# A change to a kernel

A Trainium2 kernel in raw Bass. Each change is traced through the code before it is run; then its result is given, and at the end why.

## The inputs

From the reference program:

~~~python
kernel_name = 'mk_adaln_d1_jaxref_r8_967b26'
~~~

The reference program's inputs, by name, type and shape:

~~~text
L0_attn_x: float32 [1, 2048, 128]
L0_attn_w_qkv: float32 [384, 128]
L0_attn_w_gated: float32 [128, 128]
L0_attn_w_proj: float32 [128, 128]
L0_attn_gn_weight: float32 [128]
L0_attn_gn_bias: float32 [128]
L0_ffn_weight_q: int8 [128, 128]
L0_ffn_weight_scale: float32 [128]
L0_ffn_bias: float32 [128]
L0_c: float32 [1, 128]
L0_wmod: float32 [128, 768]
~~~

## The kernel

This version passes the check below. Parts that the changes do not touch are left out, as marked.

~~~python
from contextlib import ExitStack
import numpy as np
import concourse.bass as bass
from concourse import mybir
F32 = mybir.dt.float32
BF16 = mybir.dt.bfloat16
I32 = mybir.dt.int32
ALU = mybir.AluOpType
ACT = mybir.ActivationFunctionType
AX = mybir.AxisListType
P = 128
T = 2048
C = 128
H, D = 16, 8
L = 32
NJ = P // L
NG = H // NJ
TILES = T // P
GT = 2
GROUPS = TILES // GT
# ... lines 21 to 33 stand in the diff
    _n += _w
CONSTS = _n
# ... lines 36 to 67 stand in the diff
def build(nc, x, wqkv, wgate, wproj, gnw, gnb, wq8, wscale, fbias, cvec, wmod, consts, out):
    with ExitStack() as ctx:
        def sb(name, shape, dt=F32):
            return ctx.enter_context(nc.sbuf_tensor(name, shape, dt))
        def sem(name):
            return ctx.enter_context(nc.semaphore(name))
        X = sb("X", [P, TILES, C])
        K = sb("K", [P, CONSTS])
        Wqkv = sb("Wqkv", [C, 3 * C])
        Wg = sb("Wg", [C, C])
# ... lines 78 to 83 left out
        const = {k: K[:, a:b] for k, (a, b) in AT.items()}
# ... lines 85 to 103 left out
        st1 = sb("st1", [P, TILES, 6])
        mv1 = sb("mv1", [P, TILES, 2])
        ve1 = sb("ve1", [P, TILES])
        rs1 = sb("rs1", [P, TILES])
        XN = sb("XN", [P, 2, GT, C])
        HT = sb("HT", [C, GROUPS, GW])
        SG = sb("SG", [C, T])
        T1 = sb("T1", [P, 2, 2 * C])
# ... lines 112 to 125 stand in the diff
        gmv = sb("gmv", [C, 2])
        ghead = sb("ghead", [C, 2])
        nmw = sb("nmw", [C, 1])
        WpW = sb("WpW", [C, C])
        WpB = sb("WpB", [C, C])
        WpN = sb("WpN", [C, C])
        WA = sb("WA", [C, C])
# ... lines 133 to 138 left out
        st2 = sb("st2", [P, TILES, 6])
        mv2 = sb("mv2", [P, TILES, 2])
        ve2 = sb("ve2", [P, TILES])
        rs2 = sb("rs2", [P, TILES])
        nb2 = sb("nb2", [P, TILES])
# ... lines 144 to 146 left out
        am = sb("am", [P, TILES])
        xs = sb("xs", [P, TILES])
        rx = sb("rx", [P, TILES])
        U = sb("U", [P, 2, GT, C])
        rbias = sb("rbias", [P, 2])
        XQ = sb("XQ", [C, 2, GW], BF16)
# ... lines 153 to 155 left out
        pH = bank("pH")
        pQ = [bank("pQ0"), bank("pQ1")]
        pR = bank("pR")
        pK = bank("pK")
        pA = [bank("pA0"), bank("pA1")]
        pY = bank("pY")
        pP = [pA[0], pA[1], pY, pH]
        pU = [pR, pK]
        pF = [pQ[0], pQ[1]]
        pT = [pA[0], pA[1]]
        pL = [pY, pH]
        x_loaded = [sem(f"x_loaded{g}") for g in range(GROUPS)]
        consts_loaded = sem("consts_loaded")
        ident_loaded = sem("ident_loaded")
        mod_loaded = sem("mod_loaded")
        mod_rows_loaded = sem("mod_rows_loaded")
        weights_loaded = sem("weights_loaded")
        out_weights_loaded = sem("out_weights_loaded")
        qg_zeroed, vb_zeroed, vx_zeroed = sem("qg_zeroed"), sem("vb_zeroed"), sem("vx_zeroed")
        silu_ready, silu_rows = sem("silu_ready"), sem("silu_rows")
        mod_psum, mcol_ready, mrow_ready = sem("mod_psum"), sem("mcol_ready"), sem("mrow_ready")
# ... lines 177 to 192 stand in the diff
        gate_ready, prep_step, gated_y = sem("gate_ready"), sem("prep_step"), sem("gated_y")
        wa_ready, wb_ready = sem("wa_ready"), sem("wb_ready")
        proj_psum, x2_ready = sem("proj_psum"), sem("x2_ready")
        xb_ready = sem("xb_ready")
        ln2_stats, ln2_mv, ln2_ve, ln2_rstd = sem("ln2_stats"), sem("ln2_mv"), sem("ln2_ve"), sem("ln2_rstd")
        nb2_ready = sem("nb2_ready")
        z_ready, zc_ready, h2_ready = sem("z_ready"), sem("zc_ready"), sem("h2_ready")
        amax_ready, xs_ready, rx_ready = sem("amax_ready"), sem("xs_ready"), sem("rx_ready")
        u_ready, u_psum, xq_ready = sem("u_ready"), sem("u_psum"), sem("xq_ready")
        ffn_psum, out_ready = sem("ffn_psum"), sem("out_ready")
        out_stored = [sem(f"out_stored{b}") for b in range(4)]
        last_stored = sem("last_stored")
# ... lines 205 to 208 left out
        def _(sp):
            def load_x(g):
                sp.dma_start(X[:, GT * g:GT * g + GT, :], x_tiles[:, GT * g:GT * g + GT, :]).then_inc(x_loaded[g], 16)
            load_x(0)
            sp.dma_start(Cc[:], cvec).then_inc(mod_loaded, 16)
            sp.dma_start(Wmod[:, 0:2 * C], wmod[:, 0:2 * C]).then_inc(mod_loaded, 16)
            sp.dma_start(K[:, 0:P], consts[:, 0:P]).then_inc(ident_loaded, 16)
            sp.dma_start(Wqkv[:], wqkv).then_inc(weights_loaded, 16)
            load_x(1)
            sp.dma_start(K[:, P:CONSTS], consts[:, P:CONSTS]).then_inc(consts_loaded, 16)
            sp.dma_start(Wg[:], wgate).then_inc(weights_loaded, 16)
            load_x(2)
            sp.dma_start(Wmod[:, 2 * C:6 * C], wmod[:, 2 * C:6 * C]).then_inc(mod_rows_loaded, 16)
            for g in range(3, GROUPS):
                load_x(g)
            sp.dma_start(Wp[:], wproj).then_inc(out_weights_loaded, 16)
            sp.dma_start(W8[:], wq8).then_inc(out_weights_loaded, 16)
            sp.dma_start(Gn[:, 0:1], gnw).then_inc(out_weights_loaded, 16)
# ... lines 227 to 243 stand in the diff
            for i in range(GT):
                n = GT * (GROUPS - 1) + i
                sp.wait_ge(out_ready, n + 1)
                sp.dma_start(out_tiles[:, n, :], OUT[:, (GROUPS - 1) % 4, i, :]).then_inc(last_stored, 16)
            for b in range(4):
                sp.wait_ge(out_stored[b], 16 * ((GROUPS - 2 - b) // 4 + 1))
            sp.wait_ge(last_stored, 16 * GT)
        @block.gpsimd
        def _(pool):
            pool.memset(expo[:], -0.5)
            pool.memset(rbias[:, 0:1], ROUND)
            pool.memset(rbias[:, 1:2], -ROUND)
            pool.memset(VX[:], 0.0).then_inc(vx_zeroed, 1)
            def ln1_root(g):
                t = slice(GT * g, GT * g + GT)
                pool.wait_ge(ln1_mv, GT * (g + 1))
# ... lines 260 to 265 stand in the diff
                pool.tensor_tensor(rs2[:, t], ve2[:, t], expo[:], ALU.pow).then_inc(ln2_rstd, 1)
            def add_rotations(g):
                for i in range(GT):
# ... lines 269 to 275 stand in the diff
                pool.wait_ge(y_ready, g + 1)
                pool.wait_ge(g_ready, g + 1)
                t = slice(GW * g, GW * g + GW)
                pool.tensor_tensor(SGY[:, t], Y[:, t], SG[:, t], ALU.mult).then_inc(gated_y, 1)
            def gated_weights():
                pool.wait_ge(gate_ready, 2)
                pool.tensor_tensor(gscale[:], Frow[:, 0, :], gate[:, 1, :], ALU.mult).then_inc(prep_step, 1)
                pool.tensor_tensor(WpG[:], Wp[:], gate[:, 0, :], ALU.mult).then_inc(prep_step, 1)
                pool.tensor_tensor(gbias[:], Frow[:, 1, :], gate[:, 1, :], ALU.mult).then_inc(gates_ready, 1)
                pool.wait_ge(prep_step, 1)
                pool.tensor_tensor(wf[:], wf0[:], gscale[:], ALU.mult).then_inc(prep_step, 1)
            def normed_weights():
                pool.wait_ge(prep_step, 2)
                pool.tensor_scalar(WpW[:], WpG[:], Gn[:, 0:1], None, ALU.mult).then_inc(gates_ready, 1)
                pool.tensor_scalar(WpB[:], WpG[:], Gn[:, 1:2], None, ALU.mult).then_inc(gates_ready, 1)
            def split_weights(k):
                part, rest, after = [(0, wf, wf1), (1, wf1, wf2), (2, wf2, None)][k]
                pool.wait_ge(prep_step, 3 + 2 * k)
                ins = pool.tensor_copy(wpart[:, part, :], rest[:])
                if after is None:
                    ins.then_inc(gates_ready, 1)
                else:
                    ins.then_inc(prep_step, 1)
                    pool.wait_ge(prep_step, 4 + 2 * k)
                    pool.tensor_tensor(after[:], rest[:], wpart[:, part, :], ALU.subtract).then_inc(prep_step, 1)
            pool.memset(QG[:, 0], 0.0)
            ln1_root(0)
            ln1_root(1)
# ... lines 304 to 312 stand in the diff
                    add_rotations(g + 2)
                if g + 4 < GROUPS:
                    ln1_root(g + 4)
                if g == 3:
# ... lines 317 to 323 left out
            for g in range(EARLY, GROUPS):
                gate_y(g)
            def add_bias(g):
                if g >= 6:
                    pool.wait_ge(out_ready, GT * (g - 5))
                pool.tensor_tensor(XB[:, g % 6], X2[:, g % 6], gbias[:, None, :].to_broadcast([P, GT, C]),
                                   ALU.add).then_inc(xb_ready, 1)
            def add_shift(g):
# ... lines 332 to 334 left out
                pool.tensor_tensor(H2[:, g % 3], ZC[:, g % 2], mrow[:, 1:2, :].to_broadcast([P, GT, C]), ALU.add)\
# ... lines 336 to 350 left out
        def _(act):
            act.wait_ge(mod_loaded, 32)
            act.activation(silu_c[:], Cc[:], ACT.Silu).then_inc(silu_ready, 1)
            def norm_in(g):
                act.wait_ge(mcol_ready, 2)
                act.wait_ge(ht_psum, g + 1)
                act.activation(HT[:, g, :], pH[:, 0:GW], ACT.Identity, bias=mcol[:, 0:1], scale=mcol[:, 1:2])\
# ... lines 358 to 364 stand in the diff
                act.activation(SG[:, t:t + 2 * GW], pQ[k][:], ACT.Silu).then_inc(g_ready, 2)
            def spread_k(g):
                act.wait_ge(consts_loaded, 16)
                act.wait_ge(kt_psum, g + 1)
# ... lines 369 to 416 stand in the diff
                act.wait_ge(proj_psum, g + 1)
                if g >= 6:
                    act.wait_ge(xb_ready, g - 5)
                    act.wait_ge(zc_ready, g - 5)
                act.copy(X2[:, g % 6], pP[g % 4][:, 0:GW].rearrange("p (i c) -> p i c", i=GT)).then_inc(x2_ready, 1)
            def normed_x(g):
# ... lines 423 to 425 left out
                for i in range(GT):
                    n = GT * g + i
                    act.activation(Z[:, g % 2, i, :], X2[:, g % 6, i, :], ACT.Identity, bias=nb2[:, n:n + 1],
                                   scale=rs2[:, n:n + 1]).then_inc(z_ready, 1)
            def quantize(g):
# ... lines 431 to 434 left out
                for i in range(GT):
                    n = GT * g + i
                    act.activation(U[:, b, i, :], H2[:, g % 3, i, :], ACT.Identity, bias=rbias[:, 0:1],
                                   scale=rx[:, n:n + 1]).then_inc(u_ready, 1)
# ... lines 439 to 442 left out
            def unbias(g):
# ... lines 444 to 447 left out
                act.activation(XQ[:, b, :], pU[b][:, 0:GW], ACT.Identity, bias=rbias[:, 1:2]).then_inc(xq_ready, 1)
# ... lines 449 to 451 left out
            act.activation(WA[:], WpW[:], ACT.Copy, scale=grs[:]).then_inc(wa_ready, 1)
# ... lines 453 to 475 left out
        def _(dve):
            def ln1(g):
                dve.wait_ge(x_loaded[g], 16)
                for i in range(GT):
                    n = GT * g + i
                    dve.bn_stats(st1[:, n, :], X[:, n, :]).then_inc(ln1_stats, 1)
                for i in range(GT):
                    n = GT * g + i
                    dve.wait_ge(ln1_stats, n + 1)
# ... lines 485 to 555 stand in the diff
            def gates(k):
                raw = mrow[:, ::3, :]
                if k == 0:
                    dve.wait_ge(mrow_ready, 1)
                    dve.scalar_tensor_tensor(gate_abs[:], raw, -1.0, raw, ALU.mult, ALU.max).then_inc(mod_step, 1)
                    dve.tensor_scalar(gate_sgn[:], raw, 0.0, 2.0, ALU.is_ge, ALU.mult).then_inc(mod_step, 1)
                elif k == 1:
                    dve.tensor_scalar(cb1[:], mrow[:, 2, :], 1.0, None, ALU.add)
                    dve.wait_ge(mod_step, 4)
                    dve.tensor_scalar(gate_big[:], gate_abs[:], 0.25, None, ALU.max).then_inc(mod_step, 1)
                else:
                    dve.wait_ge(mod_step, 5)
                    dve.scalar_tensor_tensor(gate[:], gate_sgn[:], -1.0, gate_big[:], ALU.add, ALU.mult)\
                        .then_inc(gate_ready, 1)
                    dve.wait_ge(out_weights_loaded, 16 * 6)
# ... lines 571 to 576 stand in the diff
            dve.tensor_copy(mcol[:, 0:1], pA[0][:, 0:1]).then_inc(mcol_ready, 1)
            dve.tensor_scalar(mcol[:, 1:2], pA[0][:, 1:2], 1.0, None, ALU.add).then_inc(mcol_ready, 1)
            ln1(1)
            dve.wait_ge(silu_ready, 1)
# ... lines 581 to 629 stand in the diff
            dve.wait_ge(gn_step, 1)
            dve.scalar_tensor_tensor(gmv[:, 1:2], gmv[:, 0:1], gmv[:, 0:1], gmv[:, 1:2], ALU.mult, ALU.add)\
                .then_inc(gn_step, 1)
            dve.wait_ge(gn_psum, 1)
            dve.tensor_copy(ghead[:], pR[:, 0:2]).then_inc(gn_step, 1)
            dve.wait_ge(gn_step, 3)
            dve.tensor_scalar(gsq[:], ghead[:, 0:1], ghead[:, 0:1], LN_EPS, ALU.mult, ALU.subtract)\
                .then_inc(gn_step, 1)
            dve.tensor_tensor(nmw[:], ghead[:, 0:1], Gn[:, 0:1], ALU.mult).then_inc(gn_step, 1)
            dve.wait_ge(gn_step, 4)
            dve.scalar_tensor_tensor(gve[:], ghead[:, 1:2], -1.0, gsq[:], ALU.mult, ALU.subtract).then_inc(gn_ve, 1)
            dve.wait_ge(gn_step, 5)
            dve.wait_ge(gates_ready, 3)
            dve.tensor_scalar(WpN[:], WpG[:], nmw[:], None, ALU.mult).then_inc(gn_step, 1)
            dve.wait_ge(gn_step, 6)
            dve.wait_ge(gn_rstd, 1)
            dve.scalar_tensor_tensor(WB[:], WpN[:], grs[:], WpB[:], ALU.mult, ALU.add).then_inc(wb_ready, 1)
            def shift(g):
                t = slice(GT * g, GT * g + GT)
                dve.wait_ge(ln2_rstd, g + 1)
                dve.scalar_tensor_tensor(nb2[:, t], mv2[:, t, 0], -1.0, rs2[:, t], ALU.mult, ALU.mult)\
# ... lines 651 to 659 left out
            def variance(g):
                t = slice(GT * g, GT * g + GT)
                dve.wait_ge(ln2_mv, GT * (g + 1))
                dve.tensor_scalar(ve2[:, t], mv2[:, t, 1], LN_EPS, None, ALU.add).then_inc(ln2_ve, 1)
            def modulate(g):
# ... lines 665 to 667 left out
                dve.tensor_tensor(ZC[:, g % 2], Z[:, g % 2], cb1[:, None, :].to_broadcast([P, GT, C]), ALU.mult)\
                    .then_inc(zc_ready, 1)
            def finish(g, i):
# ... lines 671 to 675 left out
                dve.scalar_tensor_tensor(OUT[:, g % 4, i, :], pF[b][:, P * i:P * i + P], xs[:, n:n + 1],
                                         XB[:, g % 6, i, :], ALU.mult, ALU.add).then_inc(out_ready, 1)
# ... lines 678 to 682 left out
            def scale(g):
# ... lines 684 to 713 left out
            scale(last - 2)
# ... lines 715 to 718 left out
            scale(last - 1)
            inverse(last - 1)
            absmax(last)
            scale(last)
# ... lines 723 to 728 left out
            for i in range(GT):
# ... lines 730 to 733 left out
                dve.scalar_tensor_tensor(OUT[:, last % 4, i, :], pL[i][:, 0:P], xs[:, n:n + 1],
                                         XB[:, last % 6, i, :], ALU.mult, ALU.add).then_inc(out_ready, 1)
        @block.tensor
        def _(pe):
            ident = const["ident"]
            def keep_warm(n):
                for _ in range(n):
                    pe.matmul(pA[1][:, 0:P], warm[:], warm[:], start=True, stop=True)
            pe.wait_ge(warm_zeroed, 1)
            keep_warm(9)
            pe.wait_ge(mod_loaded, 32)
            pe.wait_ge(silu_ready, 1)
            pe.matmul(pA[0][:, 0:1], Wmod[:, 0:C], silu_c[:], start=True, stop=True)
# ... lines 747 to 757 stand in the diff
            def project_qkv(g, i):
                n = GT * g + i
                pe.wait_ge(weights_loaded, 32)
# ... lines 761 to 778 stand in the diff
                pe.matmul(pQ[k][:, GW * half:GW * half + GW], Wg[:], HT[:, g, :], start=True, stop=True)\
# ... lines 780 to 810 stand in the diff
                    pe.wait_ge(a_ready, n - 1)
                for m in range(NJ):
                    t = slice(P * i + L * m, P * i + L * m + L)
                    ins = pe.matmul(pA[n % 2][:, P * m:P * m + P],
                                    KX[:, b, NJ * i + m, :, :].rearrange("p j s -> p (j s)"), QG[:, b, :, t],
                                    start=True, stop=True)
                ins.then_inc(a_psum, 1)
            def times_v(g, i):
                b, n = g % 2, GT * g + i
                pe.wait_ge(a_ready, n + 1)
# ... lines 821 to 836 stand in the diff
            transpose_x(0)
            keep_warm(2)
            for i in range(GT):
                project_qkv(0, i)
            transpose_x(1)
# ... lines 842 to 884 stand in the diff
                b = g % 4
                if g == 2:
                    pe.wait_ge(y_ready, GROUPS)
                if g == 3:
                    pe.wait_ge(ht_ready, GROUPS)
                if g >= 4:
                    pe.wait_ge(x2_ready, g - 3)
                pe.matmul(pP[b][:, 0:GW], ident, X[:, GT * g:GT * g + GT, :].rearrange("p i c -> p (i c)"),
                          start=True, stop=False, skip_group_check=True)
            def project_out(g):
                b = g % 4
                pe.wait_ge(gated_y, g + 1)
                for i in range(GT):
                    t = slice(GW * g + P * i, GW * g + P * i + P)
                    dst = pP[b][:, P * i:P * i + P]
                    pe.matmul(dst, SG[:, t], WB[:], start=False, stop=False, skip_group_check=True)
                    ins = pe.matmul(dst, SGY[:, t], WA[:], start=False, stop=True, skip_group_check=True)
                ins.then_inc(proj_psum, 1)
            def transpose_u(g):
# ... lines 904 to 907 left out
                for i in range(GT):
                    ins = pe.transpose(pU[b][:, P * i:P * i + P], U[:, b, i, :], ident)
                ins.then_inc(u_psum, 1)
            def feed_forward(g):
# ... lines 912 to 915 left out
                for i in range(GT):
                    for w in range(3):
                        ins = pe.matmul(pF[b][:, P * i:P * i + P], XQ[:, b, P * i:P * i + P], wpart[:, w, :],
                                        start=(w == 0), stop=(w == 2))
                ins.then_inc(ffn_psum, 1)
            residual(3)
            late_gate(EARLY)
# ... lines 923 to 925 left out
            pe.matmul(pR[:, 0:2], const["heads"], gmv[:], start=True, stop=True).then_inc(gn_psum, 1)
# ... lines 927 to 950 left out
            def feed_forward_tile(i):
                pe.wait_ge(xq_ready, GROUPS - 1 + i + 1)
                for w in range(3):
                    ins = pe.matmul(pL[i][:, 0:P], XQ[:, (GROUPS - 1) % 2, P * i:P * i + P], wpart[:, w, :],
# ... lines 955 to 961 left out
def kernel(**inputs):
# ... lines 963 to 966 left out
    rows = np.concatenate([order, C + order, 2 * C + np.arange(C)])
# ... lines 968 to 988 left out
~~~

## The check

Each version is built for the chip and then run in the instruction-level simulator with its race detector on. The run must end, and the outputs must be finite and agree with the reference within bounds. A version can fail by a data race, a semaphore race, a deadlock, NaN or inf, wrong values, a read of memory that it has not written, or a refusal by the build. The simulator fills memory that was never written with NaN and refuses most reads of bytes that still belong to an earlier tile.

## Change 1, to the kernel above

~~~diff
--- before.py
+++ after.py
@@ -21,13 +21,12 @@
 GW = GT * P
 NC = GW // L
 EARLY = 4
-SLOTS = NC + 1
+BLOCKS = NJ + 1
 LN_EPS = 1e-5
 Q_EPS = 1e-6
 Q_MAX = 127.0
 ROUND = 12582912.0
-WIDTHS = dict(ident=P, ropec=TILES * 2 * D, ropes=TILES * 2 * D, mask=P, qdec=L, vdec=H, jmask=NJ, kmask=L,
-              decay=SLOTS, heads=P)
+WIDTHS = dict(ident=P, ropec=2 * C, ropes=2 * C, carry=P, mask=L, kmask=L, jmask=NJ, heads=P)
 AT, _n = {}, 0
 for _k, _w in WIDTHS.items():
     AT[_k] = (_n, _n + _w)
@@ -36,32 +35,32 @@
 def constants():
     gamma = 1.0 - 2.0 ** (-5.0 - np.arange(H))
     half = np.arange(0, D, 2, dtype=np.float32)
-    inv_freq = (np.float32(1.0) / np.float32(10000.0) ** (half / np.float32(D))).astype(np.float32)
-    t = np.arange(T, dtype=np.float32)
-    angle = (t[:, None] * inv_freq[None, :]).astype(np.float32).astype(np.float64)
-    scale = ((half + 0.4 * D) / (1.4 * D))[None, :].astype(np.float64) ** ((t - T // 2) / 512.0)[:, None]
-    cos, sin = np.cos(angle), np.sin(angle)
+    freq = (np.float32(1.0) / np.float32(10000.0) ** (half / np.float32(D))).astype(np.float64)
+    step = ((half + 0.4 * D) / (1.4 * D)).astype(np.float64) ** (1.0 / 512.0)
+    growth = gamma[:, None] * step[None, :]
+    p = np.arange(P)
+    def frame(fn, sign):
+        return fn(p[:, None] * freq[None, :])[:, None, :] * growth[None] ** (sign * p[:, None, None])
     def table(first, second):
-        return np.concatenate([first, second], axis=1)
-    ropec = np.stack([table(cos * scale, cos * scale), table(cos / scale, cos / scale)], axis=1)
-    ropes = np.stack([table(-sin * scale, sin * scale), table(-sin / scale, sin / scale)], axis=1)
-    by_tile = lambda a: a.reshape(TILES, P, 2 * D).transpose(1, 0, 2).reshape(P, TILES * 2 * D)
-    p = np.arange(P)
-    pos = np.arange(L)
+        return np.stack([first, second], axis=2).reshape(P, C)
+    cq, sq, ck, sk = frame(np.cos, 1.0), frame(np.sin, 1.0), frame(np.cos, -1.0), frame(np.sin, -1.0)
+    scale = D ** -0.5
+    carry = np.zeros((H, 2, D // 2, H, 2, D // 2))
+    for h in range(H):
+        for i in range(D // 2):
+            cos, sin, by = np.cos(P * freq[i]), np.sin(P * freq[i]), growth[h, i] ** P
+            carry[h, 0, i, h, 0, i] = carry[h, 1, i, h, 1, i] = by * cos
+            carry[h, 1, i, h, 0, i] = by * sin
+            carry[h, 0, i, h, 1, i] = -by * sin
     head_of = p // D
-    j, s = p // L, p % L
-    head = NJ * np.arange(NG)[None, :] + j[:, None]
-    mask = (pos[None, None, :] >= s[:, None, None]) * gamma[head][:, :, None] ** (-float(L)) * D ** -0.5
     c = {
         "ident": np.eye(P),
-        "ropec": by_tile(ropec),
-        "ropes": by_tile(ropes),
-        "mask": mask.reshape(P, P),
-        "qdec": gamma[head_of][:, None] ** pos[None, :],
-        "vdec": gamma[None, :] ** (L - p % L)[:, None],
+        "ropec": np.concatenate([scale * table(cq, cq), table(ck, ck)], axis=1),
+        "ropes": np.concatenate([scale * table(-sq, sq), table(-sk, sk)], axis=1),
+        "carry": carry.reshape(P, P),
+        "mask": np.arange(L)[None, :] >= (p % L)[:, None],
+        "kmask": (head_of % NJ)[:, None] == (np.arange(L) // D)[None, :],
         "jmask": (head_of % NJ)[:, None] == np.arange(NJ)[None, :],
-        "kmask": ((head_of % NJ)[:, None] == (pos // D)[None, :]) * D ** -0.5,
-        "decay": np.where(np.arange(SLOTS)[None, :] == 0, 0.0, gamma[head_of][:, None] ** float(L)),
         "heads": (head_of[:, None] == head_of[None, :]) / -float(D),
     }
     return np.concatenate([np.asarray(c[k], np.float32) for k in WIDTHS], axis=1)
@@ -112,14 +111,13 @@
         T2 = sb("T2", [P, 2, 2 * C])
         QK = sb("QK", [P, 2, GT, 2 * C])
         VD = sb("VD", [P, 2, GT, C])
+        QT = sb("QT", [C, 2, GW])
         QG = sb("QG", [C, 2, NG, GW])
         KX = sb("KX", [C, 2, NC, NJ, L])
-        VX = sb("VX", [P, 2, NC, NG, L])
-        VB = sb("VB", [P, 2, GT, NJ, C])
+        VX = sb("VX", [P, 2, NC * NG, NJ, D])
+        VB = sb("VB", [P, 2, NJ, GT, C])
         AM = sb("AM", [P, 3, NJ * P])
-        KV = sb("KV", [C, 2, L, SLOTS])
-        SC = sb("SC", [C, 2, L, SLOTS])
-        DEC = sb("DEC", [C, L, SLOTS])
+        SC = sb("SC", [C, 4, BLOCKS, L])
         Y = sb("Y", [C, T])
         SGY = sb("SGY", [C, T])
         gst = sb("gst", [C, GROUPS, 6])
@@ -177,16 +175,18 @@
         mod_step = sem("mod_step")
         gates_ready = sem("gates_ready")
         ln1_stats, ln1_mv, ln1_ve, ln1_rstd = sem("ln1_stats"), sem("ln1_mv"), sem("ln1_ve"), sem("ln1_rstd")
+        xn_first = sem("xn_first")
         xn_ready, ht_psum, ht_ready = sem("xn_ready"), sem("ht_psum"), sem("ht_ready")
         qkv_psum = sem("qkv_psum")
         g_psum, g_ready = sem("g_psum"), sem("g_ready")
         rope_parts, qk_ready, vd_ready = sem("rope_parts"), sem("qk_ready"), sem("vd_ready")
-        qt_psum, kt_psum, kx_ready = sem("qt_psum"), sem("kt_psum"), sem("kx_ready")
-        qg_first, qg_ready = sem("qg_first"), sem("qg_ready")
+        kt_psum, kx_ready = sem("kt_psum"), sem("kx_ready")
+        qt_ready, qg_loaded = sem("qt_ready"), [sem("qg_loaded0"), sem("qg_loaded1")]
         warm_zeroed = sem("warm_zeroed")
         vb_loaded = [sem("vb_loaded0"), sem("vb_loaded1")]
-        vx_ready = sem("vx_ready")
-        kv_psum, kv_ready, states_ready = sem("kv_psum"), sem("kv_ready"), sem("states_ready")
+        vj_psum, vx_ready = sem("vj_psum"), sem("vx_ready")
+        states_zeroed = sem("states_zeroed")
+        kv_psum, states_ready = sem("kv_psum"), sem("states_ready")
         a_psum, a_ready, y_partial = sem("a_psum"), sem("a_ready"), sem("y_partial")
         y_psum, y_ready, gn_stats = sem("y_psum"), sem("y_ready"), sem("gn_stats")
         gn_step, gn_psum, gn_ve, gn_rstd = sem("gn_step"), sem("gn_psum"), sem("gn_ve"), sem("gn_rstd")
@@ -227,17 +227,32 @@
             sp.dma_start(Gn[:, 1:2], gnb).then_inc(out_weights_loaded, 16)
             sp.dma_start(Frow[:, 0, :], wscale.partition_broadcast(P)).then_inc(out_weights_loaded, 16)
             sp.dma_start(Frow[:, 1, :], fbias.partition_broadcast(P)).then_inc(out_weights_loaded, 16)
-            def spread_v(g):
+            def prefix_v(g):
                 b = g % 2
                 sp.wait_ge(vd_ready, GT * (g + 1))
                 if g >= 2:
-                    sp.wait_ge(kv_psum, g - 1)
+                    sp.wait_ge(kv_psum, GT * (g - 1))
                 for m in range(NJ):
                     rows = slice(L * m, L * m + L)
-                    sp.dma_start(VB[rows, b, :, m, :], VD[rows, b, :, :]).then_inc(vb_loaded[b], 16)
+                    sp.dma_start(VB[rows, b, m:NJ].rearrange("p k i c -> p k (i c)"),
+                                 VD[rows, b].rearrange("p i c -> p (i c)")[:, None, :].to_broadcast([L, NJ - m, GW]))\
+                        .then_inc(vb_loaded[b], 16)
+            def spread_q(g):
+                b = g % 2
+                sp.wait_ge(qt_ready, g + 1)
+                if g == 0:
+                    sp.wait_ge(qg_zeroed, 1)
+                if g >= 2:
+                    sp.wait_ge(y_psum, g - 1)
+                for q in range(NG):
+                    rows = slice(L * q, L * q + L)
+                    sp.dma_start(QG[rows, b, q, :], QT[rows, b, :]).then_inc(qg_loaded[b], 16)
+            spread_q(0)
             sp.wait_ge(vb_zeroed, 1)
-            for g in range(GROUPS):
-                spread_v(g)
+            prefix_v(0)
+            for g in range(1, GROUPS):
+                spread_q(g)
+                prefix_v(g)
             for g in range(GROUPS - 1):
                 sp.wait_ge(out_ready, GT * (g + 1))
                 sp.dma_start(out_tiles[:, GT * g:GT * g + GT, :], OUT[:, g % 4, :, :]).then_inc(out_stored[g % 4], 16)
@@ -260,6 +275,13 @@
                 pool.tensor_scalar(ve1[:, t], mv1[:, t, 1], LN_EPS, None, ALU.add).then_inc(ln1_ve, 1)
                 pool.wait_ge(ln1_ve, g + 1)
                 pool.tensor_tensor(rs1[:, t], ve1[:, t], expo[:], ALU.pow).then_inc(ln1_rstd, 1)
+            def center(g):
+                pool.wait_ge(ln1_rstd, g + 1)
+                pool.wait_ge(ht_psum, g - 1)
+                for i in range(GT):
+                    n = GT * g + i
+                    pool.tensor_scalar(XN[:, g % 2, i, :], X[:, n, :], mv1[:, n, 0:1], rs1[:, n:n + 1],
+                                       ALU.subtract, ALU.mult).then_inc(xn_ready, 1)
             def ln2_root(g):
                 t = slice(GT * g, GT * g + GT)
                 pool.wait_ge(ln2_ve, g + 1)
@@ -269,7 +291,7 @@
                     n = GT * g + i
                     pool.wait_ge(rope_parts, 2 * (n + 1))
                     if g >= 2:
-                        pool.wait_ge(kv_psum, g - 1)
+                        pool.wait_ge(kv_psum, GT * (g - 1))
                     pool.tensor_tensor(QK[:, g % 2, i, :], T1[:, n % 2, :], T2[:, n % 2, :], ALU.add)\
                         .then_inc(qk_ready, 1)
             def gate_y(g):
@@ -304,9 +326,12 @@
             pool.memset(QG[:, 1], 0.0).then_inc(qg_zeroed, 1)
             add_rotations(0)
             ln1_root(2)
+            center(2)
             add_rotations(1)
             ln1_root(3)
             for g in range(GROUPS):
+                if g + 3 < GROUPS:
+                    center(g + 3)
                 if 1 <= g <= EARLY:
                     gate_y(g - 1)
                 if g + 2 < GROUPS:
@@ -358,7 +383,7 @@
                     .then_inc(ht_ready, 1)
             def gate_in(g):
                 act.wait_ge(g_psum, g + 1)
-                act.activation(SG[:, GW * g:GW * g + GW], pH[:, GW:2 * GW], ACT.Silu).then_inc(g_ready, 1)
+                act.activation(SG[:, GW * g:GW * g + GW], pY[:, GW:2 * GW], ACT.Silu).then_inc(g_ready, 1)
             def late_gates_in(k):
                 act.wait_ge(g_psum, EARLY + 2 * (k + 1))
                 t = GW * (EARLY + 2 * k)
@@ -369,48 +394,50 @@
                 if g >= 2:
                     act.wait_ge(a_psum, GT * (g - 1))
                 for j in range(NJ):
-                    act.activation(KX[:, g % 2, :, j, :], pK[:, 0:GW].rearrange("p (n t) -> p n t", t=L), ACT.Copy,
+                    act.activation(KX[:, g % 2, :, j, :], pK[:, GW:2 * GW].rearrange("p (n t) -> p n t", t=L), ACT.Copy,
                                    scale=const["jmask"][:, j:j + 1])\
                         .then_inc(kx_ready, 1)
-            def spread_v(g, chunks=range(NJ)):
+            def spread_v(g):
                 b = g % 2
-                act.wait_ge(vx_zeroed, 1)
-                act.wait_ge(vd_ready, GT * (g + 1))
-                if g >= 2:
-                    act.wait_ge(y_psum, g - 1)
-                src = VD[:, b].rearrange("p i (q c) -> p i q c", q=NG)
-                for m in chunks:
-                    for j in range(NJ):
-                        act.copy(VX[L * j:L * j + L, b, m::NJ, :, D * j:D * j + D],
-                                 src[L * m:L * m + L, :, :, D * j:D * j + D]).then_inc(vx_ready, 1)
-            def spread_q(g):
-                act.wait_ge(qg_zeroed, 1)
-                act.wait_ge(qt_psum, g + 1)
-                if g >= 2:
-                    act.wait_ge(y_psum, g - 1)
-                for q in range(NG):
-                    rows = slice(L * q, L * q + L)
-                    act.copy(QG[rows, g % 2, q, :], pR[rows, 0:GW]).then_inc(qg_ready, 1)
+                act.wait_ge(vj_psum, g + 1)
+                if g == 0:
+                    act.wait_ge(vx_zeroed, 1)
+                if g >= 2:
+                    act.wait_ge(y_partial, GT * (g - 1))
+                for j in range(NJ):
+                    rows = slice(L * j, L * j + L)
+                    act.copy(VX[rows, b, :, j, :], pH[rows, GW:2 * GW].rearrange("p (k e) -> p k e", e=D))\
+                        .then_inc(vx_ready, 1)
+            def keep_q(g):
+                act.wait_ge(kt_psum, g + 1)
+                if g >= 2:
+                    act.wait_ge(qg_loaded[g % 2], 16 * NG * (g // 2))
+                act.copy(QT[:, g % 2, :], pK[:, 0:GW]).then_inc(qt_ready, 1)
+            def keep_y(g):
+                act.wait_ge(y_psum, g + 1)
+                if g < EARLY:
+                    act.wait_ge(g_psum, g + 1)
+                act.copy(Y[:, GW * g:GW * g + GW], pY[:, 0:GW]).then_inc(y_ready, 1)
             norm_in(0)
             norm_in(1)
-            spread_v(0, range(NJ // 2))
+            spread_v(0)
+            keep_q(0)
             spread_k(0)
-            gate_in(0)
-            spread_v(0, range(NJ // 2, NJ))
-            gate_in(1)
-            spread_q(1)
+            keep_q(1)
             norm_in(2)
             spread_k(1)
             spread_v(1)
-            gate_in(2)
+            keep_y(0)
+            gate_in(0)
             norm_in(3)
             for g in range(1, GROUPS):
                 if g + 1 < GROUPS:
-                    spread_q(g + 1)
+                    keep_q(g + 1)
                     spread_k(g + 1)
                     spread_v(g + 1)
-                if g + 2 < EARLY:
-                    gate_in(g + 2)
+                keep_y(g)
+                if g < EARLY:
+                    gate_in(g)
                 if g + 3 < GROUPS:
                     norm_in(g + 3)
             def keep_x2(g):
@@ -485,71 +512,41 @@
                     dve.bn_aggr(mv1[:, n, :], st1[:, n, :]).then_inc(ln1_mv, 1)
             def ln1_apply(g):
                 dve.wait_ge(ln1_rstd, g + 1)
-                if g >= 2:
-                    dve.wait_ge(ht_psum, g - 1)
                 for i in range(GT):
                     n = GT * g + i
                     dve.tensor_scalar(XN[:, g % 2, i, :], X[:, n, :], mv1[:, n, 0:1], rs1[:, n:n + 1],
-                                      ALU.subtract, ALU.mult).then_inc(xn_ready, 1)
-            ropec = const["ropec"].rearrange("p (n a d) -> p n a d", n=TILES, a=2)
-            ropes = const["ropes"].rearrange("p (n a r i) -> p n a r i", n=TILES, a=2, r=2)
+                                      ALU.subtract, ALU.mult).then_inc(xn_first, 1)
             def rope(g, i):
-                b = g % 2
                 dve.wait_ge(consts_loaded, 16)
                 n = GT * g + i
                 ps = pQ[n % 2]
                 dve.wait_ge(qkv_psum, n + 1)
                 if n >= 2:
                     dve.wait_ge(qk_ready, n - 1)
-                dve.tensor_tensor(T1[:, n % 2, :].rearrange("p (a h d) -> p a h d", a=2, h=H),
-                                  ps[:, 0:2 * C].rearrange("p (a h d) -> p a h d", a=2, h=H),
-                                  ropec[:, n, :, None, :].to_broadcast([P, 2, H, D]), ALU.mult)\
-                    .then_inc(rope_parts, 1)
-                for a in range(2):
-                    src = ps[:, C * a:C * a + C].rearrange("p (h r i) -> p h r i", h=H, r=2)
-                    ins = dve.tensor_tensor(
-                        T2[:, n % 2, C * a:C * a + C].rearrange("p (h r i) -> p h r i", h=H, r=2),
-                        src[:, :, ::-1, :], ropes[:, n, a, None, :, :].to_broadcast([P, H, 2, D // 2]), ALU.mult)
-                ins.then_inc(rope_parts, 1)
-            def decay_v(g, i):
+                dve.tensor_tensor(T1[:, n % 2, :], ps[:, 0:2 * C], const["ropec"], ALU.mult).then_inc(rope_parts, 1)
+                by_half = lambda u: u.rearrange("p (h r i) -> p h r i", r=2, i=D // 2)
+                dve.tensor_tensor(by_half(T2[:, n % 2, :]), by_half(ps[:, 0:2 * C])[:, :, ::-1, :],
+                                  by_half(const["ropes"]), ALU.mult).then_inc(rope_parts, 1)
+            def keep_v(g, i):
                 b, n = g % 2, GT * g + i
-                ps = pQ[n % 2]
                 if i == 0 and g >= 2:
                     dve.wait_ge(vb_loaded[b], 16 * NJ * (g // 2))
-                    dve.wait_ge(vx_ready, NJ * NJ * (g - 1))
-                dve.tensor_tensor(VD[:, b, i, :].rearrange("p (h d) -> p h d", h=H),
-                                  ps[:, 2 * C:3 * C].rearrange("p (h d) -> p h d", h=H),
-                                  const["vdec"][:, :, None].to_broadcast([P, H, D]), ALU.mult)\
-                    .then_inc(vd_ready, 1)
-            def decay_y(g):
-                dve.wait_ge(y_psum, g + 1)
-                dve.tensor_tensor(Y[:, GW * g:GW * g + GW].rearrange("p (n t) -> p n t", t=L),
-                                  pY[:, 0:GW].rearrange("p (n t) -> p n t", t=L),
-                                  const["qdec"][:, None, :].to_broadcast([C, NC, L]), ALU.mult).then_inc(y_ready, 1)
-            def states(g):
-                b = g % 2
-                if g >= 2:
-                    dve.wait_ge(y_psum, g - 1)
-                if g == 0:
-                    dve.memset(KV[:, 0, :, 0:1], 0.0).then_inc(kv_ready, 1)
-                else:
-                    dve.wait_ge(states_ready, g)
-                    dve.tensor_copy(KV[:, b, :, 0], SC[:, 1 - b, :, NC]).then_inc(kv_ready, 1)
-                dve.wait_ge(kv_psum, g + 1)
-                dve.tensor_tensor(KV[:, b, :, 1:SLOTS].rearrange("p e n -> p n e"),
-                                  pR[:, GW:2 * GW].rearrange("p (n e) -> p n e", e=L),
-                                  const["kmask"][:, None, :].to_broadcast([C, NC, L]), ALU.mult).then_inc(kv_ready, 1)
-                dve.wait_ge(kv_ready, 2 * (g + 1))
-                dve.tensor_tensor_scan(SC[:, b].rearrange("p e n -> p (e n)"), DEC[:].rearrange("p e n -> p (e n)"),
-                                       KV[:, b].rearrange("p e n -> p (e n)"), 0.0, ALU.mult, ALU.add)\
+                dve.tensor_copy(VD[:, b, i, :], pQ[n % 2][:, 2 * C:3 * C]).then_inc(vd_ready, 1)
+            def states(n):
+                dve.wait_ge(kv_psum, n + 1)
+                if n >= 4:
+                    dve.wait_ge(y_psum, n // GT - 1)
+                dve.tensor_tensor(SC[:, n % 4], pR[:, 0:BLOCKS * L].rearrange("p (k e) -> p k e", e=L),
+                                  const["kmask"][:, None, :].to_broadcast([C, BLOCKS, L]), ALU.mult)\
                     .then_inc(states_ready, 1)
             def mask_scores(n):
                 dve.wait_ge(a_psum, n + 1)
                 if n >= 3:
                     dve.wait_ge(y_partial, n - 2)
-                dve.tensor_tensor(AM[:, n % 3, :].rearrange("p (m t) -> p m t", m=NJ),
-                                  pA[n % 2][:].rearrange("p (m t) -> p m t", m=NJ),
-                                  const["mask"][:, None, :].to_broadcast([P, NJ, P]), ALU.mult).then_inc(a_ready, 1)
+                dve.tensor_tensor(AM[:, n % 3, :].rearrange("p (m t) -> p m t", t=L),
+                                  pA[n % 2][:].rearrange("p (m t) -> p m t", t=L),
+                                  const["mask"][:, None, :].to_broadcast([P, NJ * NG, L]), ALU.mult)\
+                    .then_inc(a_ready, 1)
             def group_stats(g):
                 dve.wait_ge(y_ready, g + 1)
                 dve.bn_stats(gst[:, g, :], Y[:, GW * g:GW * g + GW]).then_inc(gn_stats, 1)
@@ -571,6 +568,7 @@
                     dve.tensor_copy(wf0[:], W8[:]).then_inc(gate_ready, 1)
             dve.memset(warm[:], 0.0).then_inc(warm_zeroed, 1)
             dve.memset(VB[:], 0.0).then_inc(vb_zeroed, 1)
+            dve.memset(SC[:, 3, :, :], 0.0).then_inc(states_zeroed, 1)
             ln1(0)
             ln1_apply(0)
             dve.wait_ge(mod_psum, 1)
@@ -581,49 +579,35 @@
             dve.memset(silu_b[:], 1.0).then_inc(mod_step, 1)
             dve.wait_ge(mod_step, 1)
             dve.tensor_scalar(silu_b[:], silu_b[:], silu_c[:], None, ALU.mult).then_inc(silu_rows, 1)
-            dve.wait_ge(consts_loaded, 16)
-            dve.tensor_copy(DEC[:], const["decay"][:, None, :].to_broadcast([C, L, SLOTS])).then_inc(mod_step, 1)
             ln1_apply(1)
             for i in range(GT):
                 rope(0, i)
-            for i in range(GT):
-                decay_v(0, i)
+                keep_v(0, i)
             ln1(2)
-            dve.wait_ge(qt_psum, 1)
-            dve.wait_ge(qg_zeroed, 1)
-            for q in range(NG):
-                rows = slice(L * q, L * q + L)
-                dve.tensor_copy(QG[rows, 0, q, :], pR[rows, 0:GW]).then_inc(qg_first, 1)
             for i in range(GT):
                 rope(1, i)
-                decay_v(1, i)
-            ln1_apply(2)
+                keep_v(1, i)
             ln1(3)
             mask_scores(0)
             dve.wait_ge(mod_psum, 2)
             dve.tensor_copy(mrow[:], pY[:].rearrange("p (a c) -> p a c", a=4)).then_inc(mrow_ready, 1)
-            mask_scores(1)
-            dve.wait_ge(mod_step, 2)
-            states(0)
             for g in range(GROUPS):
                 if g >= 1:
                     mask_scores(GT * g)
                     group_stats(g - 1)
-                    mask_scores(GT * g + 1)
-                if g + 3 < GROUPS:
-                    ln1_apply(g + 3)
+                mask_scores(GT * g + 1)
+                states(GT * g)
                 if g + 2 < GROUPS:
                     rope(g + 2, 0)
-                    decay_v(g + 2, 0)
+                    keep_v(g + 2, 0)
+                states(GT * g + 1)
+                if g + 2 < GROUPS:
                     rope(g + 2, 1)
-                    decay_v(g + 2, 1)
-                if g + 1 < GROUPS:
-                    states(g + 1)
+                    keep_v(g + 2, 1)
                 if g + 4 < GROUPS:
                     ln1(g + 4)
                 if g < 3:
                     gates(g)
-                decay_y(g)
             group_stats(GROUPS - 1)
             dve.wait_ge(gn_stats, GROUPS)
             dve.bn_aggr(gmv[:], gst[:].rearrange("p g s -> p (g s)")).then_inc(gn_step, 1)
@@ -747,11 +731,14 @@
             pe.matmul(pA[0][:, 1:2], Wmod[:, C:2 * C], silu_c[:], start=True, stop=True).then_inc(mod_psum, 1)
             def transpose_x(g):
                 pe.wait_ge(ident_loaded, 16)
-                pe.wait_ge(xn_ready, GT * (g + 1))
+                if g < 2:
+                    pe.wait_ge(xn_first, GT * (g + 1))
+                else:
+                    pe.wait_ge(xn_ready, GT * (g - 1))
                 if g >= 1:
                     pe.wait_ge(ht_ready, g)
                 if g >= 2:
-                    pe.wait_ge(g_ready, min(g, EARLY))
+                    pe.wait_ge(vx_ready, NJ * (g - 1))
                 for i in range(GT):
                     ins = pe.transpose(pH[:, P * i:P * i + P], XN[:, g % 2, i, :], ident)
                 ins.then_inc(ht_psum, 1)
@@ -761,18 +748,23 @@
                 pe.wait_ge(ht_ready, g + 1)
                 if n >= 2:
                     pe.wait_ge(vd_ready, n - 1)
-                pe.matmul(pQ[n % 2][:, 0:3 * C], HT[:, g, P * i:P * i + P], Wqkv[:], start=True, stop=True)\
+                tokens = HT[:, g, P * i:P * i + P]
+                pe.matmul(pQ[n % 2][:, 0:2 * C], tokens, Wqkv[:, 0:2 * C], start=True, stop=True)
+                pe.matmul(pQ[n % 2][:, 2 * C:3 * C], tokens, Wqkv[:, 2 * C:3 * C], start=True, stop=True)\
                     .then_inc(qkv_psum, 1)
-            def q_spread(g):
-                if g == 0:
-                    pe.wait_ge(qg_first, NG)
-                else:
-                    pe.wait_ge(qg_ready, NG * g)
+            def project_heads_v(g):
+                pe.wait_ge(ht_ready, min(g + 2, GROUPS))
+                if g >= 1:
+                    pe.wait_ge(vx_ready, NJ * g)
+                values = Wqkv[:, 2 * C:3 * C].rearrange("c (q j e) -> c j q e", q=NG, j=NJ)
+                for k in range(NC):
+                    for j in range(NJ):
+                        ins = pe.matmul(pH[L * j:L * j + L, GW + L * k:GW + L * k + L], HT[:, g, L * k:L * k + L],
+                                        values[:, j], start=True, stop=True, skip_group_check=True)
+                ins.then_inc(vj_psum, 1)
             def project_gate(g):
-                pe.wait_ge(ht_ready, max(g + 1, 2))
-                if g >= 1:
-                    pe.wait_ge(g_ready, g)
-                pe.matmul(pH[:, GW:2 * GW], Wg[:], HT[:, g, :], start=True, stop=True).then_inc(g_psum, 1)
+                pe.wait_ge(weights_loaded, 32)
+                pe.matmul(pY[:, GW:2 * GW], Wg[:], HT[:, g, :], start=True, stop=True).then_inc(g_psum, 1)
             def late_gate(g):
                 k, half = (g - EARLY) // 2, (g - EARLY) % 2
                 pe.wait_ge(vd_ready, TILES)
@@ -780,31 +772,29 @@
                     .then_inc(g_psum, 1)
             def transpose_qk(g):
                 b = g % 2
-                if g == 1:
-                    pe.wait_ge(qg_first, NG)
-                if g >= 2:
-                    pe.wait_ge(kv_ready, 2 * g)
                 if g >= 1:
+                    pe.wait_ge(qt_ready, g)
                     pe.wait_ge(kx_ready, NJ * g)
                 for i in range(GT):
                     pe.wait_ge(qk_ready, GT * g + i + 1)
-                    ins = pe.transpose(pR[:, P * i:P * i + P], QK[:, b, i, 0:C], ident)
-                ins.then_inc(qt_psum, 1)
-                for i in range(GT):
-                    ins = pe.transpose(pK[:, P * i:P * i + P], QK[:, b, i, C:2 * C], ident)
+                    ins = pe.transpose(pK[:, P * i:P * i + P], QK[:, b, i, 0:C], ident)
+                for i in range(GT):
+                    ins = pe.transpose(pK[:, GW + P * i:GW + P * i + P], QK[:, b, i, C:2 * C], ident)
                 ins.then_inc(kt_psum, 1)
-            def chunk_states(g):
-                b = g % 2
+            def chunk_states(g, i):
+                b, n = g % 2, GT * g + i
                 pe.wait_ge(vb_loaded[b], 16 * NJ * (g // 2 + 1))
-                q_spread(max(g, 1))
-                if g >= 1:
-                    pe.wait_ge(kv_ready, 2 * g)
-                for i in range(GT):
-                    for q in range(NG):
-                        ch = slice(L * q, L * q + L)
-                        ins = pe.matmul(pR[ch, GW + P * i:GW + P * i + P], QK[:, b, i, C + L * q:C + L * q + L],
-                                        VB[:, b, i, :, ch], start=True, stop=True)
-                ins.then_inc(kv_psum, 1)
+                if n == 0:
+                    pe.wait_ge(states_zeroed, 1)
+                else:
+                    pe.wait_ge(states_ready, n)
+                for q in range(NG):
+                    ch = slice(L * q, L * q + L)
+                    pe.matmul(pR[ch, L:BLOCKS * L], QK[:, b, i, C + L * q:C + L * q + L], VB[:, b, :, i, ch],
+                              start=True, stop=False, skip_group_check=True)
+                pe.matmul(pR[:, 0:BLOCKS * L], const["carry"],
+                          SC[:, (n - 1) % 4, NJ:BLOCKS, :].to_broadcast([C, BLOCKS, L]),
+                          start=False, stop=True, skip_group_check=True).then_inc(kv_psum, 1)
             def scores(g, i):
                 b, n = g % 2, GT * g + i
                 if n >= 2:
@@ -821,16 +811,19 @@
                 for m in range(NJ):
                     k = NJ * i + m
                     for q in range(NG):
-                        ins = pe.matmul(pY[L * q:L * q + L, L * k:L * k + L], VX[:, b, k, q, :],
+                        ins = pe.matmul(pY[L * q:L * q + L, L * k:L * k + L],
+                                        VX[:, b, NG * k + q].rearrange("p j e -> p (j e)"),
                                         AM[:, n % 3, P * m + L * q:P * m + L * q + L],
                                         start=(k == 0), stop=False, skip_group_check=True)
                 ins.then_inc(y_partial, 1)
             def times_states(g, i):
                 b = g % 2
-                pe.wait_ge(states_ready, g + 1)
-                for k in range(NJ * i, NJ * i + NJ):
+                n = GT * g + i
+                pe.wait_ge(states_ready, n + 1)
+                for m in range(NJ):
+                    k = NJ * i + m
                     for q in range(NG):
-                        ins = pe.matmul(pY[L * q:L * q + L, L * k:L * k + L], SC[:, b, :, k],
+                        ins = pe.matmul(pY[L * q:L * q + L, L * k:L * k + L], SC[:, n % 4, m, :],
                                         QG[:, b, q, L * k:L * k + L], start=False, stop=True, skip_group_check=True)
                 if i == GT - 1:
                     ins.then_inc(y_psum, 1)
@@ -842,43 +835,41 @@
             pe.wait_ge(mod_rows_loaded, 16)
             pe.wait_ge(silu_rows, 1)
             pe.matmul(pY[:], silu_b[:], Wmod[:, 2 * C:6 * C], start=True, stop=True).then_inc(mod_psum, 1)
+            project_heads_v(0)
             transpose_qk(0)
-            project_qkv(1, 0)
-            project_gate(0)
-            project_qkv(1, 1)
+            for i in range(GT):
+                project_qkv(1, i)
             pe.wait_ge(mcol_ready, 2)
             for g in range(GROUPS):
-                q_spread(g)
+                b = g % 2
+                pe.wait_ge(qg_loaded[b], 16 * NG * (g // 2 + 1))
                 pe.wait_ge(kx_ready, NJ * (g + 1))
                 scores(g, 0)
+                if g + 1 < GROUPS:
+                    transpose_qk(g + 1)
                 if g == 0:
-                    project_gate(1)
-                    transpose_qk(1)
                     transpose_x(2)
-                    scores(g, 1)
-                    chunk_states(0)
+                scores(g, 1)
+                if g + 1 < GROUPS:
+                    project_heads_v(g + 1)
+                chunk_states(g, 0)
+                if g == 0:
                     pe.wait_ge(mrow_ready, 1)
                 else:
-                    if g + 1 < GROUPS:
-                        transpose_qk(g + 1)
-                    scores(g, 1)
                     pe.wait_ge(y_ready, g)
-                pe.wait_ge(vx_ready, NJ * NJ * (g + 1))
+                    pe.wait_ge(g_ready, min(g, EARLY))
+                pe.wait_ge(vx_ready, NJ * (g + 1))
                 times_v(g, 0)
                 if g + 2 < GROUPS:
                     project_qkv(g + 2, 0)
-                else:
-                    times_states(g, 0)
+                chunk_states(g, 1)
                 times_v(g, 1)
                 if g + 2 < GROUPS:
                     project_qkv(g + 2, 1)
-                if g + 1 < GROUPS:
-                    chunk_states(g + 1)
-                if g + 2 < EARLY:
-                    project_gate(g + 2)
-                if g + 2 < GROUPS:
-                    times_states(g, 0)
+                times_states(g, 0)
                 times_states(g, 1)
+                if g < EARLY:
+                    project_gate(g)
                 if g + 3 < GROUPS:
                     transpose_x(g + 3)
             def residual(g):
~~~

### Trace

1. The diff in order.
   - Constants: `SLOTS` becomes `BLOCKS = NJ + 1 = 5`. `qdec`, `vdec` and `decay` go, `carry` arrives, and the rope tables become per tile.
   - Buffers: QT added, VX/VB/SC reshaped, KV and DEC removed.
   - Semaphores: `xn_first`, `qt_ready`, `qg_loaded`, `vj_psum` and `states_zeroed` added; `qg_first`, `qg_ready`, `qt_psum` and `kv_ready` removed.
   - SP: `spread_v` becomes `prefix_v`; `spread_q` by DMA is added.
   - Pool: `center(g)` normalizes groups 2 and up; `kv_psum` is now counted per tile.
   - ACT: gate read from pY, V spread from pH, `keep_q` and `keep_y` from pK and pY.
   - DVE: `rope`, `keep_v`, `states(n)` and `mask_scores` rewritten; `decay_y` and the DEC copy removed; SC slot 3 zeroed; loop reordered.
   - PE: `project_heads_v` on pH, gate on pY, both transposes on pK, states with a carry matmul on pR.

2. Does the new algebra hold? The scores carry gamma^(t-s) from `growth ** (sign * p)`, and `D ** -0.5` sits in the q tables. For a new tile the state needs growth^P times a rotation by -P. `carry[h,1,i,h,0,i] = by * sin` and `carry[h,0,i,h,1,i] = -by * sin`, used as the stationary operand, give exactly that. VB block k holds chunks 0..k, so SC block m holds the state before chunk m, as `SC[:, n % 4, m, :]` reads. This agrees.

3. Does accumulation in pR overwrite or add stale data? Each q issues a `start=True` matmul into columns 32..159. The Trainium skill's page on PSUM says that this clears the bits of the whole bank in the written quadrants. The carry matmul with `start=False` then adds on columns 32..159 and overwrites 0..31. Stale columns 0..31 therefore cannot enter.

4. Can PE and ACT meet in pH? `project_heads_v(0)` waits `ht_ready` 2. `transpose_x(2)` waits `vx_ready` 4. `project_heads_v(1)` waits `ht_ready` 3, and `transpose_x(3)` waits `vx_ready` 8. At g = 5, `project_heads_v(6)` waits `ht_ready` 8, from `norm_in(7)`, whose transpose is issued at the end of g = 4. The accesses alternate.

5. Can they meet in pY? `keep_y(g)` waits `g_psum` g+1 for g below 4, so the gate matmul has finished. PE waits `y_ready` g and `g_ready` min(g,4) before `times_v(g, 0)`, and for g = 0 it waits `mrow_ready`. In pK, `transpose_qk(1)` waits `qt_ready` 1 and `kx_ready` 4. Both banks are guarded.

6. Are the new DMA semaphores unambiguous? `qg_loaded[0]` reaches 64 from `spread_q(0)`. The next increments need `qt_ready` 3, which follows the wait for 64 in `keep_q(2)`, and `y_psum` 1, which follows the PE wait. `vb_loaded[0]` goes past 64 only after `vd_ready` 6 and `kv_psum` 2, both behind the waits for 64.

7. SC slots: `states(4)` waits `y_psum` 1, after tiles 0 and 1 were read. Slot 3 is zeroed before chunk 0 through `states_zeroed`, and `states(3)` waits `kv_psum` 4. XN slot 0 is rewritten by `center(2)` behind `ht_psum` 1. None of these leaves an open access.

8. SBUF shrinks by the printed lines: KV, the old SC and DEC held 576 + 576 + 288 = 1440 floats per partition, while QT and the new SC hold 512 + 640 = 1152. K falls from 989 to 964 columns. The `const["carry"]` read on PE follows its wait on `kx_ready`, whose producer waited `consts_loaded`.

9. Removed blocks and their counts. One removed pair is:
   `dve.wait_ge(consts_loaded, 16)`
   `dve.tensor_copy(DEC[:], ...).then_inc(mod_step, 1)`
   The removed `dve.wait_ge(mod_step, 2)` guarded DEC. `rope` still waits `consts_loaded` itself, so the first line is covered. Does anything still count on the increment?

   Old `mod_step` values: `dve.memset(silu_b[:], 1.0)` gives 1, DEC gives 2, and the two instructions of `gates(0)`, gate_abs and gate_sgn, give 3 and 4. `gates(1)` has `dve.wait_ge(mod_step, 4)`, then gate_big gives 5. `gates(2)` has `dve.wait_ge(mod_step, 5)`. Every threshold was met exactly.

   New values: silu_b gives 1, and `gates(0)` gives 2 and 3. The `gates` function is unchanged and still waits for 4 in `k == 1`. No line added by the diff increments `mod_step`; the new memset of SC increments `states_zeroed`. Some unchanged lines on other engines are left out, but the old waits for 2, 4 and 5 match the printed increments one for one, so no hidden increment is indicated.

10. Does execution reach that wait? At g = 0, PE runs `scores(0,0)`, `transpose_qk(1)`, `transpose_x(2)`, `scores(0,1)` and `project_heads_v(1)`. It then runs `chunk_states(0,0)` with `vb_loaded[0]` at 64, and `times_v` after `mrow_ready`. DVE does `mask_scores(1)`, `states(0)`, `rope(2,0)`, `states(1)`, `rope(2,1)`, `ln1(4)` and `gates(0)`; no cycle appears.

    At g = 1, DVE does `mask_scores(2)`, `group_stats(0)`, `mask_scores(3)`, its states and ropes, and `ln1(5)`. It then issues the cb1 instruction and stops at `mod_step >= 4`, the value being 3. Its only remaining increments, gate_big and later, stand behind this wait on the same queue.

11. Consequence: DVE never issues `mask_scores(4)`, so `a_ready` stays at 4. PE's `times_v(2, 0)` needs `a_ready` 5 and stops. ACT then lacks `y_psum` 3, and SP's output stores wait for `out_ready`. The run cannot end, on any schedule.

12. Weighing: the PSUM sharing, DMA semaphores and slot reuse close by named waits. The missing `mod_step` increment is certain and comes in the second loop trip, before any output is stored. The forecast is a hang on DVE in `gates(1)`.

Verdict before the run: it deadlocks (chance of passing: 3 in 100).

### Result

The version deadlocked.

~~~text
DeadlockException: Deadlock detected!
simulate(): machine quiescent with 41 timeline(s) still parked — deadlock:
  Core 0: DVE waits for an instruction of its own.
  Core 0: DVE is stuck at I-813 (TensorScalarPtr, kernel.py:562): mod_step (Sem122) is 3 and must be >= 4. DVE I-813 (Tens
~~~

## Why change 1 failed

Another version passed the same check. Against the failing version:

~~~diff
--- before.py
+++ after.py
@@ -558,10 +558,10 @@
                     dve.tensor_scalar(gate_sgn[:], raw, 0.0, 2.0, ALU.is_ge, ALU.mult).then_inc(mod_step, 1)
                 elif k == 1:
                     dve.tensor_scalar(cb1[:], mrow[:, 2, :], 1.0, None, ALU.add)
-                    dve.wait_ge(mod_step, 4)
+                    dve.wait_ge(mod_step, 3)
                     dve.tensor_scalar(gate_big[:], gate_abs[:], 0.25, None, ALU.max).then_inc(mod_step, 1)
                 else:
-                    dve.wait_ge(mod_step, 5)
+                    dve.wait_ge(mod_step, 4)
                     dve.scalar_tensor_tensor(gate[:], gate_sgn[:], -1.0, gate_big[:], ALU.add, ALU.mult)\
                         .then_inc(gate_ready, 1)
                     dve.wait_ge(out_weights_loaded, 16 * 6)
~~~

The fault is a semaphore threshold left behind when an increment was deleted. Before the change, `mod_step` rose on DVE to 1 at `dve.memset(silu_b[:], 1.0)`, to 2 at `dve.tensor_copy(DEC[:], ...)`, and to 3 and 4 at gate_abs and gate_sgn in `gates(0)`.

The change deletes the DEC copy with its `.then_inc(mod_step, 1)`. After `gates(0)` the count is therefore 3, yet `gates(1)` still has `dve.wait_ge(mod_step, 4)`. The next printed increment is gate_big, the instruction behind that wait on the same queue. That is the message's "mod_step (Sem122) is 3 and must be >= 4" and "DVE waits for an instruction of its own".

The repair lowers the waits to 3 and 4. Three covers silu_b, gate_abs and gate_sgn; four adds gate_big, which `gate` reads. Each wait again covers its producers, so this cures the fault and does not merely silence the check.

The rule, that a wait passes only when increments can reach its threshold, comes from the code and the message. A chip run was not made, but the Trainium skill's page on debugging hangs names an unsatisfiable set of semaphore waits as a cause of hangs, so a chip would hang too.

The trace in hindsight. The forecast was right, and by the true cause. Step 9 decided it: it lists the old values 1 to 4 against the waits, drops DEC, and gets 3 against an unchanged 4. Step 10 places the stop in `gates(1)` at g = 1, which matches the message's count and engine.

No step that carries the forecast is false. Step 1's words "the rope tables become per tile" hold only in the sense of tile-local positions: the old tables had one entry per tile, and the new ones are a single table that every tile shares. Recounts agree: K from 989 to 964 columns, 1440 against 1152 floats, `a_ready` at 4 when tile 4 needs 5. Step 9 leans on unprinted lines for hidden increments; the reported value 3 settles that. The other version's pass, with only the two thresholds changed, bears out the conclusions of steps 2 to 8, for the simulator only.

To carry over. When a change deletes an instruction that increments a shared counting semaphore, recount every remaining wait on that semaphore, including those in functions the diff does not touch.
